# A change to a kernel

A Trainium2 kernel in raw Bass. Each change is traced through the code before it is run; then its result is given, and at the end why.

## The inputs

From the reference program:

~~~python
kernel_name = 'mk_gps_d1_gnn_r8_7035f7'
~~~

The reference program's inputs, by name, type and shape:

~~~text
x: float32 [6250, 256]
src: int32 [100000]
dst: int32 [100000]
edge_type_8: int32 [100000]
L0_gnn_bases: float32 [2, 30, 256, 256]
L0_gnn_coeffs: float32 [2, 8, 30]
L0_gnn_self_loops: float32 [2, 256, 256]
L0_mix_wq: float32 [256, 256]
L0_mix_bq: float32 [256]
L0_mix_wk: float32 [256, 256]
L0_mix_bk: float32 [256]
L0_mix_wv: float32 [256, 256]
L0_mix_bv: float32 [256]
L0_mix_wo: float32 [256, 256]
L0_mix_bo: float32 [256]
L0_ffn_router_w: float32 [32, 256]
L0_ffn_router_b: float32 [32]
L0_ffn_W1: float32 [32, 256, 64]
L0_ffn_b1: float32 [32, 64]
L0_ffn_W2: float32 [32, 64, 256]
L0_ffn_b2: float32 [32, 256]
~~~

## The kernel

This version passes the check below. Parts that the changes do not touch are left out, as marked.

~~~python
from contextlib import ExitStack
import numpy as np
import concourse.bass as bass
from concourse import mybir
F32 = mybir.dt.float32
F32R = mybir.dt.float32r
BF16 = mybir.dt.bfloat16
I32 = mybir.dt.int32
ALU = mybir.AluOpType
ACT = mybir.ActivationFunctionType
AX = mybir.AxisListType
ds = bass.ds
P = 128
N, D = 6250, 256
NB = -(-N // P)
NP = NB * P
LAST = N - (NB - 1) * P
H2 = D // P
# ... lines 19 to 21 left out
NBASE = 30
RW = R + 1
TPG = 4
NG = -(-NT // TPG)
# ... lines 26 to 38 stand in the diff
class Scope:
    def __init__(self, nc, ctx, tag):
        self.nc, self.ctx, self.tag = nc, ctx, tag
    def sb(self, name, shape, dt=F32):
        return self.ctx.enter_context(self.nc.sbuf_tensor(f"{self.tag}_{name}", shape, dt))
    def ps(self, name, shape, dt=F32):
        return self.ctx.enter_context(self.nc.psum_tensor(f"{self.tag}_{name}", shape, dt))
    def sem(self, name):
        return self.nc.alloc_semaphore(f"{self.tag}_{name}")
# ... lines 48 to 52 left out
class Shared:
    def __init__(self, nc, ctx):
        s = Scope(nc, ctx, "g")
        self.xT = s.sb("xT", [P, H2, NP])
# ... lines 57 to 60 left out
        self.iota = s.sb("iota", [P, P])
        self.ident = s.sb("ident", [P, P])
# ... lines 63 to 65 left out
        self.e_in, self.bi_out, self.bound_in, self.scattered = (s.sem(n) for n in ("e_in", "bi_out", "bound_in", "scattered"))
        self.landed = [[s.sem(f"landed{l}_{j}") for j in range(RG)] for l in range(2)]
        self.landed_back = [s.sem(f"landed_back{j}") for j in range(RG)]
        self.dve_own = s.sem("dve_own")
        self.xT_ps, self.xT_ok = s.sem("xT_ps"), s.sem("xT_ok")
        self.moved = [s.sem(f"moved{k}") for k in range(2)]
        self.agg_sems = {n: s.sem(n) for n in ("slot_ok", "groups_in", "gate", "ring_ok", "agg_ok", "agg_free",
                                               *(f"oh_ok{t}" for t in range(TPG)), *(f"oh_free{t}" for t in range(TPG)))}
        dram = lambda name, shape, dt: nc.dram_tensor(name, shape, dt).ap()
        self.table = [dram(f"table{l}", (NP * RW, D), F32) for l in range(2)]
# ... lines 76 to 83 stand in the diff
    IC = 8
    NS = D // 4 // IC
    HALVES = [slice(0, IC * D // 2), slice(IC * D // 2, IC * D)]
    with ExitStack() as ctx:
        s = Scope(nc, ctx, "pre")
# ... lines 89 to 91 left out
        st = s.sb("st", [P, 4, G])
# ... lines 93 to 96 left out
        before = s.sb("before", [P, NG - 1])
# ... lines 98 to 109 left out
        pT = s.ps("pT", [P, G, H2 * P])
        pw = s.ps("pw", [4 * R, IC * D])
        x_in, x_pad, io, const_ok = (s.sem(n) for n in ("x_in", "x_pad", "io", "const_ok"))
        e_in, bi_out, bound_in = g.e_in, g.bi_out, g.bound_in
        dve_own = g.dve_own
        var_ok, std_ok, xn_ok, xn_free = (s.sem(n) for n in ("var_ok", "std_ok", "xn_ok", "xn_free"))
        xT_ps, xT_psfree = s.sem("xT_ps"), s.sem("xT_psfree")
        bi_ok = s.sem("bi_ok")
        cf_zero, cf_in, bs_free, w_ps, w_psfree = (s.sem(n) for n in ("cf_zero", "cf_in", "bs_free", "w_ps", "w_psfree"))
        w_sb, w_out = s.sem("w_sb"), g.moved
        bs_in = [s.sem(f"bs_in{k}") for k in range(2)]
        bases = [a["L0_gnn_bases"][l].rearrange("b (q i) o -> q b (i o)", q=4) for l in range(2)]
        block = ctx.enter_context(nc.Block())
# ... lines 123 to 146 left out
            def load(l, c, k):
                take(eng, bs_free)
                for q in range(4):
                    eng.dma_start(bs[q * NBASE:(q + 1) * NBASE, k, :],
                                  bases[l][q, :, ds(c * (IC * D), IC * D)]).then_inc(bs_in[k], 16)
# ... lines 152 to 172 left out
            def seq(ins):
                ins.then_inc(dve_own, 1)
                take(eng, dve_own)
# ... lines 176 to 210 left out
        def _(eng):
            def weights(l, c, k):
                take(eng, bs_in[k], 64)
                for half in HALVES:
                    take(eng, w_psfree)
                    for n in range(half.start, half.stop, 512):
                        mm = nc.tensor.matmul(pw[:, n:n + 512], cf[:, l, :], bs[:, k, n:n + 512], start=True, stop=True)
                    mm.then_inc(w_ps, 1)
            def norm(c):
                take(eng, xn_ok)
                take(eng, xT_psfree)
                for j in range(G):
                    for h in range(H2):
                        mm = nc.tensor.transpose(pT[:, j, h * P:(h + 1) * P], xn[:, j, h * P:(h + 1) * P], g.ident[:, :])
                mm.then_inc(xT_ps, 1)
            eng.wait_ge(const_ok, 1)
            eng.wait_ge(cf_in, 128)
            steps(eng, weights, norm)
        @block.scalar
        def _(eng):
            def weights(l, c, k):
                take(eng, w_out[k], 64)
                for half in HALVES:
                    take(eng, w_ps)
                    nc.scalar.copy(wst[:, k, half], pw[:, half]).then_inc(w_sb, 1)
# ... lines 236 to 242 left out
            def norm(c):
                take(eng, var_ok)
                nc.scalar.activation(st[:, 3, :], st[:, 2, :], ACT.Sqrt).then_inc(std_ok, 1)
                take(eng, xT_ps)
                eng.sem_inc(xn_free, 1)
                for j in range(G):
                    ins = nc.scalar.copy(g.xT[:, :, ds(c * (G * P) + j * P, P)],
                                         pT[:, j, :].rearrange("p (h n) -> p h n", h=H2))
                ins.then_inc(xT_psfree, 1)
# ... lines 252 to 258 left out
def attention(nc, g, a):
    with ExitStack() as ctx:
# ... lines 261 to 270 left out
        kf = s.sb("kf", [P, 2, D])
        vb = s.sb("vb", [P, 2, H2, P + 2])
        mask = s.sb("mask", [P, P])
        kvd = s.sb("kvd", [P, H2, P])
# ... lines 275 to 281 stand in the diff
        p_ok, p_free, kt_ok, er_ok, kf_ok, kf_free = (s.sem(n) for n in ("p_ok", "p_free", "kt_ok", "er_ok", "kf_ok", "kf_free"))
        kv_done = s.sem("kv_done")
        row = lambda name: a[name].rearrange("(o d) -> o d", o=1).to_broadcast([P, D])
        mat = lambda name: a[name].rearrange("(h p) d -> p h d", p=P)
        with ExitStack() as c1:
            s1 = Scope(nc, c1, "att1")
# ... lines 288 to 291 left out
            def _(eng):
                eng.dma_start(wkv[:, :, 0:D], mat("L0_mix_wk")).then_inc(load, 16)
                eng.dma_start(wkv[:, :, D:2 * D], mat("L0_mix_wv")).then_inc(load, 16)
                eng.dma_start(bkv[:, 0:D], row("L0_mix_bk")).then_inc(load, 16)
                eng.dma_start(bkv[:, D:2 * D], row("L0_mix_bv")).then_inc(load, 16)
                eng.dma_start(wq[:, :, :], mat("L0_mix_wq")).then_inc(load, 16)
# ... lines 298 to 313 stand in the diff
                eng.sem_inc(cut_free, 2)
                with eng.Fori(0, NB // 2) as i:
                    copy(i * 2, 0)
                    copy(i * 2 + 1, 1)
                copy(NB - 1, 0)
            @block.tensor
            def _(eng):
                def project(b, k):
                    take(eng, p_free)
                    take(eng, cut_ok)
                    for h in range(H2):
                        mm = nc.tensor.matmul(pk[:, k, :], cut[:, k, h, :], wkv[:, h, :],
                                              start=(h == 0), stop=(h == H2 - 1))
                    mm.then_inc(p_ok, 1)
                def outer(k, first=False, last=False):
                    rows = LAST if last else P
                    take(eng, kf_ok)
                    for h in range(H2):
                        mm = nc.tensor.matmul(pkv[:, h, 0:P + 2], kf[0:rows, k, h * P:(h + 1) * P], vb[0:rows, k, h, :],
                                              start=first, stop=last, skip_group_check=True)
                    mm.then_inc(kv_done if last else kf_free, 1)
                eng.wait_ge(load, 128)
# ... lines 336 to 346 left out
            def _(eng):
                def seq(ins):
                    ins.then_inc(dve_own, 1)
                    take(eng, dve_own)
                def front(k):
# ... lines 352 to 354 left out
                    nc.vector.tensor_tensor(kt[:, k, :], pk[:, k, 0:D], bkv[:, 0:D], ALU.add).then_inc(kt_ok, 1)
                    nc.vector.tensor_tensor(vb[:, k, :, 0:P], pk[:, k, D:2 * D].rearrange("p (h n) -> p h n", h=H2),
                                            bkv[:, D:2 * D].rearrange("p (h n) -> p h n", h=H2), ALU.add).then_inc(p_free, 1)
                def back(k):
                    take(eng, er_ok)
                    nc.vector.scalar_tensor_tensor(out=kf[:, k, :], in0=ke[:, k, :], scalar=1.0, in1=kr[:, k, :],
                                                   op0=ALU.min, op1=ALU.add).then_inc(kf_ok, 1)
# ... lines 362 to 380 left out
            def _(eng):
                def block_k(k):
                    take(eng, kt_ok)
                    nc.scalar.activation(ke[:, k, :], kt[:, k, :], ACT.Exp)
                    nc.scalar.activation(kr[:, k, :], kt[:, k, :], ACT.Relu).then_inc(er_ok, 1)
                with eng.Fori(0, NB // 2):
                    block_k(0)
                    block_k(1)
                block_k(0)
        with ExitStack() as c2:
            queries_and_messages(nc, g, a, c2, wq, wo, bq, bo, kvd, ksd)
CHUNKS = [(n, min(n + 512, RW * D)) for n in range(0, RW * D, 512)]
# ... lines 393 to 400 left out
    def __init__(self, nc, s, g, l):
        self.nc, self.g, self.l = nc, g, l
        self.wr = s.sb("wr", [P, H2, RW, D])
        self.rows = s.sb("rows", [P, 2, RW * D])
        self.pm = s.ps("pm", [P, len(CHUNKS), 512])
        self.chunk_ok, self.chunk_free, self.rows_ok = s.sem("chunk_ok"), s.sem("chunk_free"), s.sem("rows_ok")
        self.stored = [s.sem(f"stored{k}") for k in range(2)]
    def multiply(self, eng, xT, first=0, end=len(CHUNKS)):
# ... lines 409 to 416 left out
    def multiply_split(self, eng, x, w, first=0, end=len(CHUNKS)):
# ... lines 418 to 425 left out
    def store(self, eng, b, k):
        take(eng, self.stored[k], 16)
        for n, (lo, hi) in enumerate(CHUNKS):
            take(eng, self.chunk_ok)
            ins = self.nc.scalar.copy(self.rows[:, k, lo:hi], self.pm[:, n, 0:hi - lo])
            ins.then_inc(self.chunk_free if hi < RW * D else self.rows_ok, 1)
        take(eng, self.rows_ok)
        eng.sem_inc(self.chunk_free, 1)
        eng.dma_start(table_rows(self.g, self.l, b), self.rows[:, k, :]).then_inc(self.stored[k], 16)
# ... lines 435 to 461 left out
    xb = s.sb("xb", [P, 2, D])
    ob = s.sb("ob", [P, 2, D])
# ... lines 464 to 466 left out
    dve_own = g.dve_own
    load, cut_ok, cut_free = s.sem("load"), s.sem("cut_ok"), s.sem("cut_free")
    high_ok, low_ok = s.sem("high_ok"), s.sem("low_ok")
    q_ok, q_free, qe_ok, qf_ok, nd_ok, oT_ok = (s.sem(n) for n in ("q_ok", "q_free", "qe_ok", "qf_ok", "nd_ok", "oT_ok"))
    o_ok, o_free, ob_ok, xb_free = (s.sem(n) for n in ("o_ok", "o_free", "ob_ok", "xb_free"))
    xb_in = [s.sem(f"xb_in{k}") for k in range(2)]
    ob_out = [s.sem(f"ob_out{k}") for k in range(2)]
    block = ctx.enter_context(nc.Block())
# ... lines 475 to 477 left out
        def load_x(b, k, rows=P):
            take(eng, xb_free)
            eng.dma_start(xb[0:rows, k, :], a["x"][ds(b * P, rows), :]).then_inc(xb_in[k], 16)
        def store(b, k):
            take(eng, ob_ok)
            eng.dma_start(g.base[ds(b * P, P), :], ob[:, k, :]).then_inc(ob_out[k], 16)
# ... lines 484 to 497 left out
    def _(eng):
        def step(b, k, prev):
            take(eng, cut_free)
            nc.gpsimd.tensor_copy(cut[:, k, :, :], g.xT[:, :, ds(b * P, P)]).then_inc(cut_ok, 1)
        eng.sem_inc(cut_free, 2)
        blocks_in_twos(eng, step)
# ... lines 504 to 554 left out
        def seq(ins):
            ins.then_inc(dve_own, 1)
            take(eng, dve_own)
# ... lines 558 to 604 left out
        self.oh = s.sb("oh", [P, TPG, P])
# ... lines 606 to 609 left out
        self.landed = g.landed[l]
        self.agg_ok, self.agg_free = sems["agg_ok"], sems["agg_free"]
        self.oh_ok = [sems[f"oh_ok{t}"] for t in range(TPG)]
# ... lines 613 to 694 left out
def gnn_first(nc, g, a):
    with ExitStack() as ctx:
# ... lines 697 to 701 left out
        xT = s.sb("xT", [P, H2, P])
        dm = s.sb("dm", [P, 1])
        pT = s.ps("pT", [P, 512])
        load, xn_ok, xn_free = (s.sem(n) for n in ("load", "xn_ok", "xn_free"))
        dve_own, xT_ps, xT_ok, own_in = g.dve_own, g.xT_ps, g.xT_ok, g.moved
        block = ctx.enter_context(nc.Block())
        @block.sync
        def _(eng):
            load_weights(eng, g, a, m.wr, 1, load)
            agg.count(eng)
        @block.gpsimd
        def _(eng):
            agg.gather(eng)
        @block.vector
        def _(eng):
            def seq(ins):
                ins.then_inc(dve_own, 1)
                take(eng, dve_own)
# ... lines 720 to 737 left out
        def _(eng):
            def step(b, k, prev):
# ... lines 740 to 744 left out
                for h in range(H2):
                    mm = nc.tensor.transpose(pT[:, h * P:(h + 1) * P], xn[:, h * P:(h + 1) * P], g.ident[:, :])
                mm.then_inc(xT_ps, 1)
            take(eng, agg.ring_ok)
            eng.wait_ge(load, 48)
# ... lines 750 to 754 left out
        def _(eng):
            def step(b, k, prev):
                rows = g.table[0][ds(b * (P * RW), P * RW), :].rearrange("(p r) d -> p r d", r=RW)
                eng.dma_start(own[:, k, :], rows[:, R, :]).then_inc(own_in[k], 16)
# ... lines 759 to 762 left out
                nc.scalar.copy(xT[:, :, :], pT[:, 0:D].rearrange("p (h n) -> p h n", h=H2)).then_inc(xT_ok, 1)
# ... lines 764 to 767 left out
def gnn_second(nc, g, a, r):
    with ExitStack() as ctx:
# ... lines 770 to 772 left out
        base = s.sb("base", [P, 2, D])
        sm = s.sb("sm", [P, D])
        xf = s.sb("xf", [P, 2, D])
        xfT = s.sb("xfT", [P, H2, P])
# ... lines 777 to 796 stand in the diff
            def seq(ins):
# ... lines 798 to 804 stand in the diff
                                                   in1=own[:, k, :], op0=ALU.mult, op1=ALU.add))
                eng.sem_inc(agg.agg_free, 1)
                take(eng, base_in[k], 16)
                seq(nc.vector.tensor_tensor(x2, sm[:, :], base[:, k, :], ALU.add))
# ... lines 809 to 827 stand in the diff
            def logits(k):
                take(eng, xf_ok)
                for h in range(H2):
                    mm = nc.tensor.transpose(pT[:, h * P:(h + 1) * P], xf[:, k, h * P:(h + 1) * P], g.ident[:, :])
                mm.then_inc(xT_ps, 1)
                take(eng, xfT_ok)
# ... lines 834 to 1156 stand in the diff
    padded = np.full((NTP * P,), fill, edges.dtype)
    padded[:NE] = edges
    return np.ascontiguousarray(padded.reshape(NTP, P).T)
def kernel(**inputs):
    import concourse.bacc as bacc
    from concourse.bass_utils import run_bass_kernel_spmd
    layout = dict(inputs)
    layout["src"] = by_partition(np.asarray(inputs["src"]), 0)
    layout["dst"] = by_partition(np.asarray(inputs["dst"]), PAD_DST)
    layout["edge_type_8"] = by_partition(np.asarray(inputs["edge_type_8"]), 0)
# ... lines 1167 to 1173 stand in the diff
        value = np.ascontiguousarray(value)
        arrays[f"in_{name}"] = value
        a[name] = nc.dram_tensor(f"in_{name}", value.shape, mybir.dt.from_np(value.dtype), kind="ExternalInput").ap()
    out = nc.dram_tensor("out", (N, D), F32, kind="ExternalOutput").ap()
    program(nc, a, out)
    result = run_bass_kernel_spmd(nc, [arrays], core_ids=[0])
    return result.results[0]["out"]
~~~

## The check

Each version is built for the chip and then run in the instruction-level simulator with its race detector on. The run must end, and the outputs must be finite and agree with the reference within bounds. A version can fail by a data race, a semaphore race, a deadlock, NaN or inf, wrong values, a read of memory that it has not written, or a refusal by the build. The simulator fills memory that was never written with NaN and refuses most reads of bytes that still belong to an earlier tile.

## Change 1, to the kernel above

~~~diff
--- before.py
+++ after.py
@@ -26,13 +26,14 @@
 NTP = NG * TPG
 RG = 8
 ROW = D + 4
+SKIP = 1 << 20
+XS = 8
 HD = 32
 E, HID = 32, 64
 MAXT = (NP + E * (P - 1)) // P
-TU = 4
 EPS = 1e-5
 PAD_DST = 8 * N
-assert MAXT % TU == 0
+assert MAXT % XS == 0
 def take(eng, sem, n=1):
     eng.wait_ge(sem, n)
     eng.sem_inc(sem, -n)
@@ -76,8 +77,7 @@
         self.wrel = dram("wrel", (2 * R, D * D), F32)
         self.bounds = dram("bounds", (P,), I32)
         self.base = dram("base", (NP, D), F32)
-        self.bucket = dram("bucket", ((MAXT + TU) * P, D), F32)
-        self.routed = dram("routed", (MAXT * P, D), F32)
+        self.bucket = dram("bucket", (MAXT * P, ROW), F32)
 def prepare(nc, g, a):
     G = 7
     NL = NB // G
@@ -275,7 +275,7 @@
         ksum = s.sb("ksum", [P, H2])
         ksd = s.sb("ksd", [P, H2, P])
         cut = s.sb("cut", [P, 2, H2, P])
-        zrow = s.sb("zrow", [P, D])
+        zrow = s.sb("zrow", [P, ROW])
         zrow_ok, zeroed = s.sem("zrow_ok"), s.sem("zeroed")
         cut_ok, cut_free = s.sem("cut_ok"), s.sem("cut_free")
         load, dve_own = s.sem("load"), g.dve_own
@@ -298,16 +298,16 @@
                 eng.dma_start(wo[:, :, :], mat("L0_mix_wo")).then_inc(load, 16)
                 eng.dma_start(bo[:, :], row("L0_mix_bo")).then_inc(load, 16)
                 eng.dma_start(bq[:, :], a["L0_mix_bq"]).then_inc(load, 16)
-                eng.wait_ge(zrow_ok, 1)
+                eng.wait_ge(zrow_ok, 2)
                 eng.dma_start(g.bucket.rearrange("(t p) d -> p t d", p=P),
-                              zrow[:, :].unsqueeze(1).to_broadcast([P, MAXT + TU, D])).then_inc(zeroed, 16)
-                eng.dma_start(g.routed[NB * P:MAXT * P, :].rearrange("(t p) d -> p t d", p=P),
-                              zrow[:, :].unsqueeze(1).to_broadcast([P, MAXT - NB, D])).then_inc(zeroed, 16)
-                eng.wait_ge(zeroed, 32)
+                              zrow[:, :].unsqueeze(1).to_broadcast([P, MAXT, ROW])).then_inc(zeroed, 16)
+                eng.wait_ge(zeroed, 16)
                 eng.wait_ge(load, 128)
             @block.gpsimd
             def _(eng):
                 nc.gpsimd.memset(zrow[:, :], 0.0).then_inc(zrow_ok, 1)
+                eng.wait_ge(zrow_ok, 1)
+                nc.gpsimd.memset(zrow[:, D:D + 1].bitcast(I32), SKIP).then_inc(zrow_ok, 1)
                 def copy(b, k):
                     take(eng, cut_free)
                     nc.gpsimd.tensor_copy(cut[:, k, :, :], g.xT[:, :, ds(b * P, P)]).then_inc(cut_ok, 1)
@@ -777,20 +777,27 @@
         rw = s.sb("rw", [P, H2, E])
         st = s.sb("st", [P, 12])
         eps = s.sb("eps", [P, 1])
+        rb = s.sb("rb", [P, E])
+        below = s.sb("below", [P, E])
+        lg = s.sb("lg", [P, E])
+        mx = s.sb("mx", [P, 2])
+        nodei = s.sb("nodei", [P, NB], I32)
         pT = s.ps("pT", [P, 512])
-        pl = s.ps("pl", [P, 512])
-        load, act_own = s.sem("load"), s.sem("act_own")
+        pl = s.ps("pl", [P, 2, 512])
+        load, node_ok = s.sem("load"), s.sem("node_ok")
         dve_own, xT_ps, xfT_ok, own_in = g.dve_own, g.xT_ps, g.xT_ok, g.moved
         var_ok, std_ok, xf_ok, xf_free = (s.sem(n) for n in ("var_ok", "std_ok", "xf_ok", "xf_free"))
-        xf_kept, lg_ok, lg_free = (s.sem(n) for n in ("xf_kept", "lg_ok", "lg_free"))
+        lg_ok, lg_free = s.sem("lg_ok"), s.sem("lg_free")
         base_in = [s.sem(f"base_in{k}") for k in range(2)]
         block = ctx.enter_context(nc.Block())
         @block.sync
         def _(eng):
             eng.dma_start(rw[:, :, :], a["L0_ffn_router_w"].rearrange("(h p) e -> p h e", p=P)).then_inc(load, 16)
+            eng.dma_start(rb[:, :], a["L0_ffn_router_b"].rearrange("(o d) -> o d", o=1).to_broadcast([P, E])).then_inc(load, 16)
             agg.count(eng)
         @block.gpsimd
         def _(eng):
+            eng.iota(nodei[:, :], [[P, NB]], base=0, channel_multiplier=1).then_inc(node_ok, 1)
             agg.gather(eng)
         @block.vector
         def _(eng):
@@ -798,7 +805,7 @@
                 ins.then_inc(dve_own, 1)
                 take(eng, dve_own)
             def finish(b, k):
-                x2 = r.x2[:, ds(b, 1), :].rearrange("p o d -> p (o d)")
+                x2 = r.x2[:, ds(b, 1), 0:D].rearrange("p o d -> p (o d)")
                 take(eng, agg.agg_ok)
                 take(eng, own_in[k], 16)
                 seq(nc.vector.scalar_tensor_tensor(out=sm[:, :], in0=agg.pagg[:, k, 0:D], scalar=g.dinv[:, ds(b, 1)],
@@ -809,19 +816,39 @@
                 seq(nc.vector.bn_stats(st[:, 0:6], x2))
                 nc.vector.bn_aggr(st[:, 6:8], st[:, 0:6]).then_inc(var_ok, 1)
                 take(eng, std_ok)
-                seq(nc.vector.reciprocal(st[:, 9:10], st[:, 8:9]))
-                take(eng, xf_free, 2)
-                seq(nc.vector.tensor_scalar(xf[:, k, :], x2, st[:, 6:7], st[:, 9:10], ALU.subtract, ALU.mult))
+                seq(nc.vector.reciprocal(st[:, 7:8], st[:, 8:9]))
+                take(eng, xf_free)
+                nc.vector.tensor_copy(r.x2[:, ds(b, 1), D + 1:D + 3], st[:, 6:8].unsqueeze(1))
+                seq(nc.vector.tensor_scalar(xf[:, k, :], x2, st[:, 6:7], st[:, 7:8], ALU.subtract, ALU.mult))
                 eng.sem_inc(xf_ok, 1)
-                eng.sem_inc(xf_kept, 1)
+            def choose(b, k):
+                take(eng, lg_ok)
+                seq(nc.vector.tensor_tensor(lg[:, :], pl[:, k, 0:E], rb[:, :], ALU.add))
+                eng.sem_inc(lg_free, 1)
+                seq(nc.vector.tensor_reduce(mx[:, 0:1], lg[:, :], AX.X, ALU.max))
+                seq(nc.vector.scalar_tensor_tensor(out=lg[:, :], in0=lg[:, :], scalar=mx[:, 0:1], in1=below[:, :],
+                                                   op0=ALU.is_equal, op1=ALU.mult))
+                seq(nc.vector.tensor_reduce(mx[:, 1:2], lg[:, :], AX.X, ALU.min))
+                seq(nc.vector.tensor_scalar(r.oh[:, ds(b * E, E)], below[:, :], mx[:, 1:2], None, ALU.is_equal))
+                seq(nc.vector.tensor_tensor(r.acc[:, ds(b * E + E, E)], r.acc[:, ds(b * E, E)], r.oh[:, ds(b * E, E)], ALU.add))
             def step(b, k, prev):
                 agg.onehots(eng, b, k, seq)
                 finish(b, k)
-            eng.sem_inc(xf_free, 4)
+                if prev:
+                    choose(b - 1, 1 - k)
+            eng.sem_inc(xf_free, 2)
+            eng.sem_inc(lg_free, 2)
             agg.begin(eng)
+            nc.vector.memset(r.acc[:, 0:E], 0.0)
+            nc.vector.memset(r.x2[:, :, D + 3:ROW], 0.0)
+            nc.vector.tensor_scalar(below[:, :], g.iota[:, 0:E], -float(E), None, ALU.add)
+            eng.wait_ge(node_ok, 1)
+            nc.vector.tensor_copy(r.x2[:, :, D:D + 1].bitcast(I32), nodei[:, :].unsqueeze(2))
             seq(nc.vector.memset(eps[:, :], EPS))
+            eng.wait_ge(load, 32)
             agg.first_pair(eng, seq)
             blocks_in_twos(eng, step)
+            choose(NB - 1, (NB - 1) % 2)
             agg.end(eng)
         @block.tensor
         def _(eng):
@@ -834,323 +861,225 @@
                 eng.sem_inc(xf_free, 1)
                 take(eng, lg_free)
                 for h in range(H2):
-                    mm = nc.tensor.matmul(pl[:, 0:E], xfT[:, h, :], rw[:, h, :], start=(h == 0), stop=(h == H2 - 1))
+                    mm = nc.tensor.matmul(pl[:, k, 0:E], xfT[:, h, :], rw[:, h, :], start=(h == 0), stop=(h == H2 - 1))
                 mm.then_inc(lg_ok, 1)
             def step(b, k, prev):
                 agg.sum(eng, b, k)
                 if prev:
                     logits(1 - k)
             take(eng, agg.ring_ok)
-            eng.wait_ge(load, 16)
+            eng.wait_ge(load, 32)
             blocks_in_twos(eng, step)
             logits((NB - 1) % 2)
             eng.sem_inc(agg.groups_in, -NG)
         @block.scalar
         def _(eng):
-            def logits(b):
+            def turned():
                 take(eng, xT_ps)
                 nc.scalar.copy(xfT[:, :, :], pT[:, 0:D].rearrange("p (h n) -> p h n", h=H2)).then_inc(xfT_ok, 1)
-                take(eng, lg_ok)
-                nc.scalar.copy(r.lg[:, ds(b * E, E)], pl[:, 0:E]).then_inc(lg_free, 1)
             def step(b, k, prev):
                 rows = g.table[1][ds(b * (P * RW), P * RW), :].rearrange("(p r) d -> p r d", r=RW)
                 eng.dma_start(own[:, k, :], rows[:, R, :]).then_inc(own_in[k], 16)
                 eng.dma_start(base[:, k, :], g.base[ds(b * P, P), :]).then_inc(base_in[k], 16)
                 if prev:
-                    logits(b - 1)
+                    turned()
                 take(eng, var_ok)
                 nc.scalar.activation(st[:, 8:9], st[:, 7:8], ACT.Sqrt, bias=eps[:, :]).then_inc(std_ok, 1)
-                take(eng, xf_kept)
-                nc.scalar.copy(r.xf[:, ds(b, 1), :].rearrange("p o d -> p (o d)"), xf[:, k, :]).then_inc(act_own, 1)
-                take(eng, act_own)
-                eng.sem_inc(xf_free, 1)
-            eng.sem_inc(lg_free, 1)
             blocks_in_twos(eng, step)
-            logits(NB - 1)
+            turned()
 class Routed:
-    def __init__(self, s, g):
-        self.x2 = s.sb("x2", [P, NB, D])
-        self.xf = g.xT[:, :, :].rearrange("p h n -> p (h n)").rearrange("p (b d) -> p b d", d=D)
-        self.lg = s.sb("lg", [P, NB * E])
+    def __init__(self, s):
+        self.x2 = s.sb("x2", [P, NB, ROW])
+        self.oh = s.sb("oh", [P, NB * E], BF16)
+        self.acc = s.sb("acc", [P, (NB + 1) * E], BF16)
 def experts(nc, g, a, r, out):
-    NTL = MAXT + TU
-    NR = 7
     with ExitStack() as ctx:
         s = Scope(nc, ctx, "exp")
-        w1 = s.sb("w1", [P, E, H2 * HID + 1])
-        b1 = s.sb("b1", [HID, E])
-        w2 = s.sb("w2", [HID + 1, E, D])
+        less = s.sb("less", [P, E, E])
+        rank = s.sb("rank", [P, NB * E])
+        tl = s.sb("tl", [1, MAXT, E])
         tri = s.sb("tri", [P, P], BF16)
         one = s.sb("one", [P, P], BF16)
         cnt = s.sb("cnt", [P, 4, E])
         cnti = s.sb("cnti", [P, 2, E], I32)
         pos = s.sb("pos", [P, NB])
         posi = s.sb("posi", [P, NB], I32)
-        te = s.sb("te", [1, NTL])
-        tei = s.sb("tei", [1, NTL], I32)
-        rounds = s.sb("rounds", [1, 1], I32)
-        rdf = s.sb("rdf", [1, 1])
-        xb = s.sb("xb", [P, TU, D])
-        xbT = s.sb("xbT", [P, 2, H2, P])
-        ws = s.sb("ws", [P, TU, H2 * HID + 1])
+        te = s.sb("te", [1, MAXT])
+        tei = s.sb("tei", [1, MAXT], I32)
+        xb = s.sb("xb", [P, XS, ROW])
+        w1 = s.sb("w1", [P, XS, H2 * HID + 1])
+        w2 = s.sb("w2", [HID + 1, XS, D])
+        xf = s.sb("xf", [P, 4, D])
+        xT = s.sb("xT", [P, 2, H2, P])
         hT = s.sb("hT", [HID + 1, 2, P])
-        yb = s.sb("yb", [P, 2, D])
-        one_ok, w_in, oh_ok, rank_ps, cnt_ps, pos_ok = (s.sem(n) for n in (
-            "one_ok", "w_in", "oh_ok", "rank_ps", "cnt_ps", "pos_ok"))
-        rb_in = g.moved[0]
-        dve_own, xT_ps, xT_ok = g.dve_own, g.xT_ps, g.xT_ok
-        scattered, landed = g.scattered, g.landed_back
-        xb_free = s.sem("xb_free")
-        ws_ok, ws_free, h_ps, h_ok, hT_free, y_ps, y_done, y_free, y_ok = (s.sem(n) for n in (
-            "ws_ok", "ws_free", "h_ps", "h_ok", "hT_free", "y_ps", "y_done", "y_free", "y_ok"))
-        xb_in = [s.sem(f"xb_in{k}") for k in range(TU)]
-        yb_out = [s.sem(f"yb_out{k}") for k in range(2)]
-        yg_in, yg_free, ob_ok = s.sem("yg_in"), s.sem("yg_free"), s.sem("ob_ok")
-        ob_out = [s.sem(f"ob_out{k}") for k in range(NR)]
-        with ExitStack() as c1:
-            s1 = Scope(nc, c1, "exp1")
-            less = s1.sb("less", [P, E, E])
-            rank = s1.sb("rank", [P, NB * E])
-            tl = s1.sb("tl", [1, NTL, E])
-            rb = s1.sb("rb", [P, E])
-            mx = s1.sb("mx", [P, NB])
-            oh = s1.sb("oh", [P, NB * E], BF16)
-            acc = s1.sb("acc", [P, (NB + 1) * E], BF16)
-            pr = s1.ps("pr", [P, 4, 512])
-            pc = s1.ps("pc", [P, 512])
-            block = c1.enter_context(nc.Block())
-            cuts = [(lo, min(lo + 512, NB * E)) for lo in range(0, NB * E, 512)]
-            @block.sync
-            def _(eng):
-                eng.dma_start(rb[:, :], a["L0_ffn_router_b"].rearrange("(o d) -> o d", o=1).to_broadcast([P, E])).then_inc(rb_in, 16)
+        psum = s.ps("psum", [P, 8, 512])
+        pr, pc = psum, psum
+        pT, ph, py = psum[:, 0:2, :], psum[0:HID, 2:4, :], psum[:, 4:6, :]
+        one_ok, cnt_ps, rank_ps, pos_ok, tiles_ok, ones_ok = (s.sem(n) for n in (
+            "one_ok", "cnt_ps", "rank_ps", "pos_ok", "tiles_ok", "ones_ok"))
+        dve_own, scattered = g.dve_own, g.scattered
+        xf_ok, xT_ps, xT_ok, h_ps, h_ok, y_ps, y_ok, bank_ok = (s.sem(n) for n in (
+            "xf_ok", "xT_ps", "xT_ok", "h_ps", "h_ok", "y_ps", "y_ok", "bank_ok"))
+        x_in = [s.sem(f"x_in{k}") for k in range(2)]
+        w_in = [s.sem(f"w_in{k}") for k in range(XS)]
+        landed = [s.sem(f"landed{k}") for k in range(XS)]
+        block = ctx.enter_context(nc.Block())
+        cuts = [(lo, min(lo + 512, NB * E)) for lo in range(0, NB * E, 512)]
+        HX = XS // 2
+        @block.sync
+        def _(eng):
+            eng.wait_ge(tiles_ok, 1)
+            for c in range(MAXT // HX):
+                _, chosen = nc.values_load_multi_w_load_instructions(
+                    tei[0:1, c * HX:(c + 1) * HX], engines=[eng.engine], min_val=0, max_val=E - 1,
+                    skip_runtime_bounds_check_because="the tile's expert is limited to E - 1 when it is made")
+                lo = c % 2 * HX
+                if c >= 2:
+                    for u in range(HX):
+                        eng.wait_ge(landed[lo + u], 16 * (c // 2))
+                for u in range(HX):
+                    e = chosen[u]
+                    eng.dma_start(w1[:, lo + u:lo + u + 1, :], a["ffn_first"][ds(e, 1), :, :].rearrange("e p n -> p e n")
+                                  ).then_inc(w_in[lo + u], 16)
+                    eng.dma_start(w2[:, lo + u:lo + u + 1, :], a["ffn_second"][ds(e, 1), :, :].rearrange("e p n -> p e n")
+                                  ).then_inc(w_in[lo + u], 16)
+                if c == 0:
+                    eng.wait_ge(scattered, 16 * NB)
+                eng.dma_start(xb[:, lo:lo + HX, :], g.bucket[c * HX * P:(c + 1) * HX * P, :].rearrange("(t p) d -> p t d", p=P)
+                              ).then_inc(x_in[c % 2], 16)
+            for k in range(XS):
+                eng.wait_ge(landed[k], 16 * (MAXT // XS))
+        @block.gpsimd
+        def _(eng):
+            nc.gpsimd.memset(one[:, :], 1.0).then_inc(one_ok, 1)
+            eng.wait_ge(one_ok, 1)
+            nc.gpsimd.affine_select(out=tri[:, :], in_=one[:, :], compare_op=ALU.is_gt, fill=0.0, base=0,
+                                    pattern=[[1, P]], channel_multiplier=-1).then_inc(one_ok, 1)
+            eng.wait_ge(pos_ok, 1)
+            for b in range(NB):
+                eng.indirect_dma_start(g.bucket[:, :], bass.IndirectOffsetOnAxis(ap=posi[:, b:b + 1], axis=0),
+                                       r.x2[:, b, :], None).then_inc(scattered, 16)
+            for t in range(MAXT):
+                eng.wait_ge(y_ok, t + 1)
+                eng.indirect_dma_start(out[:, :], bass.IndirectOffsetOnAxis(ap=xb[:, t % XS, D:D + 1].bitcast(I32), axis=0),
+                                       xb[:, t % XS, 0:D], None, bounds_check=N - 1, oob_is_err=False
+                                       ).then_inc(landed[t % XS], 16)
+        @block.tensor
+        def _(eng):
+            def turn(t):
+                if t >= 2:
+                    eng.wait_ge(xT_ok, t - 1)
+                eng.wait_ge(xf_ok, t + 1)
                 for h in range(H2):
-                    eng.dma_start(w1[:, :, h * HID:(h + 1) * HID],
-                                  a["L0_ffn_W1"][:, h * P:(h + 1) * P, :].rearrange("e p n -> p e n")).then_inc(w_in, 16)
-                eng.dma_start(b1[:, :], a["L0_ffn_b1"]).then_inc(w_in, 16)
-                eng.dma_start(w2[0:HID, :, :], a["L0_ffn_W2"].rearrange("e n d -> n e d")).then_inc(w_in, 16)
-                eng.dma_start(w2[HID:HID + 1, :, :], a["L0_ffn_b2"].rearrange("(o e) d -> o e d", o=1)).then_inc(w_in, 16)
-            @block.gpsimd
-            def _(eng):
-                nc.gpsimd.memset(one[:, :], 1.0).then_inc(one_ok, 1)
-                eng.wait_ge(one_ok, 1)
-                nc.gpsimd.affine_select(out=tri[:, :], in_=one[:, :], compare_op=ALU.is_gt, fill=0.0, base=0,
-                                        pattern=[[1, P]], channel_multiplier=-1).then_inc(one_ok, 1)
-                eng.wait_ge(pos_ok, 1)
-                for b in range(NB):
-                    eng.indirect_dma_start(g.bucket[:, :], bass.IndirectOffsetOnAxis(ap=posi[:, b:b + 1], axis=0),
-                                           r.xf[:, b, :], None).then_inc(scattered, 16)
-                eng.wait_ge(scattered, 16 * NB)
-            @block.tensor
-            def _(eng):
-                eng.wait_ge(one_ok, 2)
-                eng.wait_ge(oh_ok, 1)
-                nc.tensor.matmul(pc[:, 0:E], one[:, :], acc[:, NB * E:(NB + 1) * E], start=True, stop=True).then_inc(cnt_ps, 1)
-                for n, (lo, hi) in enumerate(cuts):
-                    nc.tensor.matmul(pr[:, n, 0:hi - lo], tri[:, :], oh[:, lo:hi], start=True, stop=False)
-                    mm = nc.tensor.matmul(pr[:, n, 0:hi - lo], one[:, :], acc[:, lo:hi], start=False, stop=True)
-                mm.then_inc(rank_ps, 1)
-            @block.vector
-            def _(eng):
-                def seq(ins):
-                    ins.then_inc(dve_own, 1)
-                    take(eng, dve_own)
-                nc.vector.memset(w1[HID:P, :, H2 * HID:], 0.0)
-                nc.vector.memset(hT[HID:HID + 1, :, :], 1.0)
-                row = g.iota[:, 0:E]
-                seq(nc.vector.tensor_tensor(less[:, :, :], row.unsqueeze(1).to_broadcast([P, E, E]),
-                                            row.unsqueeze(2).to_broadcast([P, E, E]), ALU.is_lt))
-                lg = r.lg[:, :].rearrange("p (b e) -> p b e", e=E)
-                most = mx[:, :].unsqueeze(2).to_broadcast([P, NB, E])
-                eng.wait_ge(rb_in, 16)
-                seq(nc.vector.tensor_tensor(lg, lg, rb[:, :].unsqueeze(1).to_broadcast([P, NB, E]), ALU.add))
-                seq(nc.vector.tensor_reduce(mx[:, :], lg, AX.X, ALU.max))
-                seq(nc.vector.tensor_tensor(lg, lg, most, ALU.is_equal))
-                seq(nc.vector.scalar_tensor_tensor(out=lg, in0=lg, scalar=-2.0 * E,
-                                                   in1=row.unsqueeze(1).to_broadcast([P, NB, E]), op0=ALU.mult, op1=ALU.add))
-                seq(nc.vector.tensor_reduce(mx[:, :], lg, AX.X, ALU.min))
-                seq(nc.vector.tensor_tensor(oh[:, :].rearrange("p (b e) -> p b e", e=E), lg, most, ALU.is_equal))
-                seq(nc.vector.memset(acc[:, 0:E], 0.0))
-                for b in range(NB):
-                    seq(nc.vector.tensor_tensor(acc[:, (b + 1) * E:(b + 2) * E], acc[:, b * E:(b + 1) * E],
-                                                oh[:, b * E:(b + 1) * E], ALU.add))
-                eng.sem_inc(oh_ok, 1)
-                take(eng, cnt_ps)
-                seq(nc.vector.tensor_scalar(cnt[:, 0, :], pc[:, 0:E], float(P - 1), None, ALU.add))
-                seq(nc.vector.tensor_copy(cnti[:, 0, :], cnt[:, 0, :]))
-                seq(nc.vector.tensor_scalar(cnti[:, 1, :], cnti[:, 0, :], 7, None, ALU.logical_shift_right))
-                seq(nc.vector.tensor_copy(cnt[:, 1, :], cnti[:, 1, :]))
-                seq(nc.vector.tensor_tensor(less[:, :, :], less[:, :, :], cnt[:, 1, :].unsqueeze(1).to_broadcast([P, E, E]),
-                                            ALU.mult))
-                seq(nc.vector.tensor_reduce(cnt[:, 2, :], less[:, :, :], AX.X, ALU.add))
-                seq(nc.vector.tensor_scalar(cnt[:, 3, :], cnt[:, 2, :], float(P), None, ALU.mult))
-                take(eng, rank_ps)
-                for n, (lo, hi) in enumerate(cuts):
-                    w = (hi - lo) // E
-                    ins = nc.vector.tensor_tensor(rank[:, lo:hi].rearrange("p (b e) -> p b e", e=E),
-                                                  pr[:, n, 0:hi - lo].rearrange("p (b e) -> p b e", e=E),
-                                                  cnt[:, 3, :].unsqueeze(1).to_broadcast([P, w, E]), ALU.add)
-                seq(ins)
-                seq(nc.vector.tensor_tensor(rank[:, :], rank[:, :], oh[:, :], ALU.mult))
-                seq(nc.vector.tensor_reduce(pos[:, :], rank[:, :].rearrange("p (b e) -> p b e", e=E), AX.X, ALU.add))
-                nc.vector.tensor_copy(posi[:, :], pos[:, :]).then_inc(pos_ok, 1)
-                seq(nc.vector.tensor_tensor(cnt[:, 0, :], cnt[:, 1, :], cnt[:, 2, :], ALU.add))
-                seq(nc.vector.tensor_tensor(tl[:, :, :], cnt[0:1, 0, :].unsqueeze(1).to_broadcast([1, NTL, E]),
-                                            g.iota[0:1, 0:NTL].unsqueeze(2).to_broadcast([1, NTL, E]), ALU.is_le))
-                seq(nc.vector.tensor_reduce(te[:, :], tl[:, :, :], AX.X, ALU.add))
-                seq(nc.vector.tensor_scalar(tei[:, :], te[:, :], float(E - 1), None, ALU.min))
-                seq(nc.vector.tensor_scalar(rdf[:, :], cnt[0:1, 0, E - 1:E], float(TU - 1), None, ALU.add))
-                seq(nc.vector.tensor_copy(rounds[:, :], rdf[:, :]))
-                seq(nc.vector.tensor_scalar(rounds[:, :], rounds[:, :], 2, None, ALU.logical_shift_right))
-                eng.wait_ge(w_in, 80)
-                nc.vector.tensor_copy(w1[0:HID, :, H2 * HID:], b1[:, :].unsqueeze(2))
-        with ExitStack() as c2:
-            s2 = Scope(nc, c2, "exp2")
-            pT = s2.ps("pT", [P, 2, 512])
-            ph = s2.ps("ph", [HID, 2, 512])
-            py = s2.ps("py", [P, 2, 512])
-            block = c2.enter_context(nc.Block())
-            def stages(eng, ahead, middle, back):
-                n = eng.value_load(rounds[0:1, 0:1], min_val=1, max_val=MAXT // TU)
-                ahead(0, 0)
-                ahead(1, 1)
-                middle(0, 0)
-                with eng.Fori(0, n) as i:
-                    for u in range(TU):
-                        ahead(i * TU + u + 2, (u + 2) % TU)
-                        middle(i * TU + u + 1, (u + 1) % TU)
-                        back(i * TU + u, u)
-            def nothing(t, u):
-                pass
-            def expert(eng, t):
-                return eng.value_load(tei[0:1, ds(t, 1)], min_val=0, max_val=E - 1)
-            @block.sync
-            def _(eng):
-                def load(t, u):
-                    take(eng, xb_free)
-                    eng.dma_start(xb[:, u, :], g.bucket[ds(t * P, P), :]).then_inc(xb_in[u], 16)
-                n = eng.value_load(rounds[0:1, 0:1], min_val=1, max_val=MAXT // TU)
-                eng.sem_inc(xb_free, TU)
-                for u in range(TU):
-                    load(u, u)
-                with eng.Fori(0, n) as i:
-                    for u in range(TU):
-                        load(i * TU + u + TU, u)
-                        take(eng, y_ok)
-                        eng.dma_start(g.routed[ds((i * TU + u) * P, P), :], yb[:, u % 2, :]).then_inc(yb_out[u % 2], 16)
-                for u in range(2, TU):
-                    eng.wait_ge(xb_in[u], 16)
-            @block.gpsimd
-            def _(eng):
-                def weights(t, u):
-                    e = expert(eng, t)
-                    take(eng, ws_free)
-                    nc.gpsimd.tensor_copy(ws[:, u, :].unsqueeze(1), w1[:, ds(e, 1), :]).then_inc(ws_ok, 1)
-                eng.sem_inc(ws_free, TU)
-                stages(eng, nothing, weights, nothing)
-            @block.tensor
-            def _(eng):
-                def ahead(t, u):
-                    take(eng, xb_in[u], 16)
-                    for h in range(H2):
-                        mm = nc.tensor.transpose(pT[:, u % 2, h * P:(h + 1) * P], xb[:, u, h * P:(h + 1) * P], g.ident[:, :])
-                    mm.then_inc(xT_ps, 1)
-                def middle(t, u):
-                    k = u % 2
-                    take(eng, ws_ok)
-                    take(eng, xT_ok)
-                    for h in range(H2):
-                        mm = nc.tensor.matmul(ph[:, k, 0:P], ws[:, u, h * HID:(h + 1) * HID], xbT[:, k, h, :],
-                                              start=(h == 0), stop=(h == H2 - 1))
-                    mm.then_inc(h_ps, 1)
-                def back(t, u):
-                    k = u % 2
-                    e = expert(eng, t)
-                    take(eng, h_ok)
-                    eng.sem_inc(ws_free, 1)
-                    take(eng, y_free)
-                    nc.tensor.matmul(py[:, k, 0:D], hT[:, k, :], w2[:, ds(e, 1), :].rearrange("p o d -> p (o d)"),
-                                     start=True, stop=True).then_inc(y_ps, 1)
-                stages(eng, ahead, middle, back)
-            @block.scalar
-            def _(eng):
-                def ahead(t, u):
-                    take(eng, xT_ps)
-                    eng.sem_inc(xb_free, 1)
-                    nc.scalar.copy(xbT[:, u % 2, :, :], pT[:, u % 2, 0:D].rearrange("p (h n) -> p h n", h=H2)).then_inc(xT_ok, 1)
-                def middle(t, u):
-                    take(eng, h_ps)
-                    take(eng, hT_free)
-                    k = u % 2
-                    nc.scalar.activation(hT[0:HID, k, :], ph[:, k, 0:P], ACT.Relu,
-                                         bias=ws[0:HID, u, H2 * HID:]).then_inc(h_ok, 1)
-                stages(eng, ahead, middle, nothing)
-            @block.vector
-            def _(eng):
-                def back(t, u):
-                    take(eng, y_ps)
-                    eng.sem_inc(hT_free, 1)
-                    take(eng, yb_out[u % 2], 16)
-                    nc.vector.tensor_scalar(yb[:, u % 2, :], py[:, u % 2, 0:D], 0.0, None, ALU.max).then_inc(y_done, 1)
-                    take(eng, y_done)
-                    eng.sem_inc(y_free, 1)
-                    eng.sem_inc(y_ok, 1)
-                eng.sem_inc(hT_free, 2)
-                eng.sem_inc(y_free, 2)
-                for k in range(2):
-                    eng.sem_inc(yb_out[k], 16)
-                stages(eng, nothing, nothing, back)
-                for k in range(2):
-                    eng.wait_ge(yb_out[k], 16)
-        with ExitStack() as c3:
-            s3 = Scope(nc, c3, "exp3")
-            yg = s3.sb("yg", [P, NR, D])
-            ob = s3.sb("ob", [P, NR, D])
-            block = c3.enter_context(nc.Block())
-            @block.sync
-            def _(eng):
-                with eng.Fori(0, NB // NR) as i:
-                    for j in range(NR):
-                        eng.wait_ge(landed[j], i * 16 + 16)
-                        eng.sem_inc(yg_in, 1)
-            @block.gpsimd
-            def _(eng):
-                for b in range(NB):
-                    if b >= NR:
-                        take(eng, yg_free)
-                    eng.indirect_dma_start(yg[:, b % NR, :], None, g.routed[:, :],
-                                           bass.IndirectOffsetOnAxis(ap=posi[:, b:b + 1], axis=0)
-                                           ).then_inc(landed[b % NR], 16)
-            @block.vector
-            def _(eng):
-                for j in range(NR):
-                    eng.sem_inc(ob_out[j], 16)
-                with eng.Fori(0, NB // NR) as i:
-                    for j in range(NR):
-                        take(eng, yg_in)
-                        take(eng, ob_out[j], 16)
-                        nc.vector.tensor_tensor(ob[:, j, :].unsqueeze(1), yg[:, j, :].unsqueeze(1), r.x2[:, ds(i * NR + j, 1), :],
-                                                ALU.add).then_inc(ob_ok, 1)
-            @block.scalar
-            def _(eng):
-                def store(b, j, rows=P):
-                    take(eng, ob_ok)
-                    eng.sem_inc(yg_free, 1)
-                    eng.dma_start(out[ds(b * P, rows), :], ob[0:rows, j, :]).then_inc(ob_out[j], 16)
-                with eng.Fori(0, NB // NR - 1) as i:
-                    for j in range(NR):
-                        store(i * NR + j, j)
-                for j in range(NR):
-                    b = NB - NR + j
-                    store(b, j, LAST if b == NB - 1 else P)
-                for j in range(NR):
-                    eng.wait_ge(ob_out[j], 16)
+                    mm = nc.tensor.transpose(pT[:, t % 2, h * P:(h + 1) * P], xf[:, t % 4, h * P:(h + 1) * P], g.ident[:, :])
+                mm.then_inc(xT_ps, 1)
+            def hidden(t):
+                u = t % XS
+                eng.wait_ge(w_in[u], 32 * (t // XS + 1))
+                if t >= 2:
+                    eng.wait_ge(h_ok, t - 1)
+                eng.wait_ge(xT_ok, t + 1)
+                for h in range(H2):
+                    mm = nc.tensor.matmul(ph[:, t % 2, 0:P], w1[:, u, h * HID:(h + 1) * HID], xT[:, t % 2, h, :],
+                                          start=(h == 0), stop=(h == H2 - 1))
+                mm.then_inc(h_ps, 1)
+            def result(t):
+                if t >= 2:
+                    eng.wait_ge(y_ok, t - 1)
+                eng.wait_ge(h_ok, t + 1)
+                nc.tensor.matmul(py[:, t % 2, 0:D], hT[:, t % 2, :], w2[:, t % XS, :], start=True, stop=True).then_inc(y_ps, 1)
+            eng.wait_ge(one_ok, 2)
+            nc.tensor.matmul(pc[:, 4, 0:E], one[:, :], r.acc[:, NB * E:(NB + 1) * E], start=True, stop=True).then_inc(cnt_ps, 1)
+            for n, (lo, hi) in enumerate(cuts):
+                nc.tensor.matmul(pr[:, n, 0:hi - lo], tri[:, :], r.oh[:, lo:hi], start=True, stop=False)
+                mm = nc.tensor.matmul(pr[:, n, 0:hi - lo], one[:, :], r.acc[:, lo:hi], start=False, stop=True)
+            mm.then_inc(rank_ps, 1)
+            eng.wait_ge(bank_ok, 1)
+            for t in range(MAXT + 2):
+                if t < MAXT:
+                    turn(t)
+                if 1 <= t <= MAXT:
+                    hidden(t - 1)
+                if t >= 2:
+                    result(t - 2)
+        @block.vector
+        def _(eng):
+            V = nc.vector
+            def seq(ins):
+                ins.then_inc(dve_own, 1)
+                take(eng, dve_own)
+            def norm(t):
+                if t % HX == 0:
+                    eng.wait_ge(x_in[t // HX % 2], 16 * (t // XS + 1))
+                if t >= 4:
+                    eng.wait_ge(xT_ps, t - 3)
+                x = xb[:, t % XS, :]
+                V.tensor_scalar(xf[:, t % 4, :], x[:, 0:D], x[:, D + 1:D + 2], x[:, D + 2:D + 3],
+                                ALU.subtract, ALU.mult).then_inc(xf_ok, 1)
+            def result(t):
+                eng.wait_ge(y_ps, t + 1)
+                x = xb[:, t % XS, 0:D]
+                V.scalar_tensor_tensor(out=x, in0=py[:, t % 2, 0:D], scalar=0.0, in1=x, op0=ALU.max, op1=ALU.add).then_inc(y_ok, 1)
+            row = g.iota[:, 0:E]
+            V.memset(hT[HID:HID + 1, :, :], 1.0).then_inc(ones_ok, 1)
+            seq(V.tensor_tensor(less[:, :, :], row.unsqueeze(1).to_broadcast([P, E, E]),
+                                row.unsqueeze(2).to_broadcast([P, E, E]), ALU.is_lt))
+            eng.wait_ge(cnt_ps, 1)
+            seq(V.tensor_scalar(cnt[:, 0, :], pc[:, 4, 0:E], float(P - 1), None, ALU.add))
+            seq(V.tensor_copy(cnti[:, 0, :], cnt[:, 0, :]))
+            seq(V.tensor_scalar(cnti[:, 1, :], cnti[:, 0, :], 7, None, ALU.logical_shift_right))
+            seq(V.tensor_copy(cnt[:, 1, :], cnti[:, 1, :]))
+            seq(V.tensor_tensor(less[:, :, :], less[:, :, :], cnt[:, 1, :].unsqueeze(1).to_broadcast([P, E, E]), ALU.mult))
+            seq(V.tensor_reduce(cnt[:, 2, :], less[:, :, :], AX.X, ALU.add))
+            seq(V.tensor_scalar(cnt[:, 3, :], cnt[:, 2, :], float(P), None, ALU.mult))
+            eng.wait_ge(rank_ps, 1)
+            for n, (lo, hi) in enumerate(cuts):
+                w = (hi - lo) // E
+                ins = V.tensor_tensor(rank[:, lo:hi].rearrange("p (b e) -> p b e", e=E),
+                                      pr[:, n, 0:hi - lo].rearrange("p (b e) -> p b e", e=E),
+                                      cnt[:, 3, :].unsqueeze(1).to_broadcast([P, w, E]), ALU.add)
+            seq(ins)
+            eng.sem_inc(bank_ok, 1)
+            seq(V.tensor_tensor(rank[:, :], rank[:, :], r.oh[:, :], ALU.mult))
+            seq(V.tensor_reduce(pos[:, :], rank[:, :].rearrange("p (b e) -> p b e", e=E), AX.X, ALU.add))
+            V.tensor_copy(posi[:, :], pos[:, :]).then_inc(pos_ok, 1)
+            seq(V.tensor_tensor(cnt[:, 0, :], cnt[:, 1, :], cnt[:, 2, :], ALU.add))
+            seq(V.tensor_tensor(tl[:, :, :], cnt[0:1, 0, :].unsqueeze(1).to_broadcast([1, MAXT, E]),
+                                g.iota[0:1, 0:MAXT].unsqueeze(2).to_broadcast([1, MAXT, E]), ALU.is_le))
+            seq(V.tensor_reduce(te[:, :], tl[:, :, :], AX.X, ALU.add))
+            V.tensor_scalar(tei[:, :], te[:, :], float(E - 1), None, ALU.min).then_inc(tiles_ok, 1)
+            for t in range(3):
+                norm(t)
+            for t in range(MAXT):
+                if t + 3 < MAXT:
+                    norm(t + 3)
+                result(t)
+        @block.scalar
+        def _(eng):
+            def turned(t):
+                eng.wait_ge(xT_ps, t + 1)
+                if t >= 2:
+                    eng.wait_ge(h_ps, t - 1)
+                nc.scalar.copy(xT[:, t % 2, :, :], pT[:, t % 2, 0:D].rearrange("p (h n) -> p h n", h=H2)).then_inc(xT_ok, 1)
+            def hidden(t):
+                if t >= 2:
+                    eng.wait_ge(y_ps, t - 1)
+                eng.wait_ge(h_ps, t + 1)
+                nc.scalar.activation(hT[0:HID, t % 2, :], ph[:, t % 2, 0:P], ACT.Relu,
+                                     bias=w1[0:HID, t % XS, H2 * HID:]).then_inc(h_ok, 1)
+            eng.wait_ge(ones_ok, 1)
+            for t in range(MAXT + 1):
+                if t < MAXT:
+                    turned(t)
+                if t >= 1:
+                    hidden(t - 1)
 def program(nc, a, out):
     with ExitStack() as ctx:
         g = Shared(nc, ctx)
         prepare(nc, g, a)
         attention(nc, g, a)
         gnn_first(nc, g, a)
-        r = Routed(Scope(nc, ctx, "rt"), g)
+        r = Routed(Scope(nc, ctx, "rt"))
         gnn_second(nc, g, a, r)
         experts(nc, g, a, r, out)
 def by_partition(edges, fill):
@@ -1167,7 +1096,11 @@
     layout["L0_gnn_coeffs"] = np.asarray(inputs["L0_gnn_coeffs"]).transpose(0, 2, 1)
     layout["L0_mix_bq"] = np.asarray(inputs["L0_mix_bq"]).reshape(H2, P).T
     layout["L0_ffn_router_w"] = np.asarray(inputs["L0_ffn_router_w"]).T
-    layout["L0_ffn_b1"] = np.asarray(inputs["L0_ffn_b1"]).T
+    first = np.zeros((E, P, H2 * HID + 1), np.float32)
+    first[:, :, :H2 * HID] = np.asarray(layout.pop("L0_ffn_W1")).reshape(E, H2, P, HID).transpose(0, 2, 1, 3).reshape(E, P, H2 * HID)
+    first[:, :HID, H2 * HID] = np.asarray(layout.pop("L0_ffn_b1"))
+    layout["ffn_first"] = first
+    layout["ffn_second"] = np.concatenate([np.asarray(layout.pop("L0_ffn_W2")), np.asarray(layout.pop("L0_ffn_b2"))[:, None, :]], 1)
     nc = bacc.Bacc("TRN2", target_bir_lowering=False, num_devices=1)
     arrays, a = {}, {}
     for name, value in layout.items():
~~~

### Trace

1. Hunks in order.
 - Constants: `SKIP`, `XS = 8`; `TU` goes.
 - `bucket` becomes (MAXT*P, ROW); `routed` goes.
 - `zrow` is [P, ROW], with an int32 `SKIP` in column D.
 - `gnn_second`: new `rb`, `below`, `lg`, `mx`, `nodei`; `pl` has two banks; `node_ok` is new; `act_own` and `xf_kept` go; `choose` is new on Vector; the Scalar copies of xf and logits go.
 - `Routed`: `x2` rows of ROW, plus bf16 `oh` and `acc`.
 - `experts`: one block, weights fetched per tile, eight-slot `xb/w1/w2`, one 8-bank `psum`, a final scatter into `out`.
 - Host: `ffn_first`, `ffn_second`.

2. Sizes. NB = 49, NP = 6272, MAXT = (6272 + 4064)//128 = 80, and 80 % 8 = 0. HX = 4 gives 20 chunks. ROW = 260. The sum of ceil(count/128) over 32 experts is at most 80, so every `posi` is below 10240 and fits `bucket`.

3. `zrow`. GpSimd memsets all 260 columns, waits for 1, then writes column D as int32 2^20 and brings `zrow_ok` to 2. Sync waits for 2. Unused bucket rows then hold x = 0, mean 0, rstd 0, index 2^20: finite, and beyond `bounds_check=N-1`. The `zeroed` wait of 16 matches the one DMA left.

4. Who writes columns D to D+3 of `r.x2` before `r.x2[:, b, :]` is scattered? D gets `nodei` = b*128 + p (iota pattern `[[P, NB]]`, at most 6271, exact in fp32). D+1:D+3 get `st[:, 6:8]`. D+3 gets the memset. 0:D comes from `seq(... x2, sm, base ...)`. All 260 are written. Pad nodes 6250 to 6271 carry indices above 6249, so they are dropped.

5. `st`. `bn_aggr` writes 6:8 and raises `var_ok`; Scalar reads 7, writes 8 and raises `std_ok`. Vector then overwrites 7 with the reciprocal. Does that race with Scalar's read? `take(eng, std_ok)` precedes it. The reciprocal is under `seq`, so the copy and the `tensor_scalar` after it see finished bytes. The copy has no wait of its own, but the `seq` right behind it, on a strict FIFO engine, precedes the next `bn_aggr`.

6. Removing `xf_kept` takes a wait from Scalar. Can `own[:, k]` be refilled while block b-2 is still being read? Scalar's step b-1 takes `var_ok` of b-1, raised after finish(b-2) and after b-1's own reads. The same covers `base`. `xf_free` starts at 2 and gains one per logits, so finish(b) needs logits(b-2), the last reader of that slot.

7. `choose`. Step b: PE does sum(b), then logits(b-1) into `pl[:, 1-k]`; Vector does finish(b), then choose(b-1, 1-k), the same bank. `lg_free` starts at 2; logits(j) needs choose(j-2), which Vector ran at its step j-1. Scalar's `turned()` for b-1 stands before the sqrt of b and needs xf of b-1 and PE's sum(b) ahead of logits(b-1), whose one-hots Vector makes before finish(b). No cycle. Tail: logits(0), `turned()`, choose(48, 0) agree. Two banks keep Vector's read away from PE's write; the Trainium skill's PSUM page makes the collision a matter of bank and quadrant.

8. Values in `choose`: `below` = e - 32; (lg == max) * below is negative at maxima and 0 elsewhere; the minimum names the first maximum; `oh` = (below == min). `acc` slot b+1 = slot b + oh, at most 49, exact in bf16. Each dependent pair is under `seq`. `rb` is read after `load` reaches 32 from two DMAs. `acc[:, 0:E]` and `below` are set before the loop, with `seq` instructions between.

9. Experts' PSUM. Cuts of 1568 columns give banks 0 to 3; the count takes bank 4. Later pT uses 0-1, ph 2-3, py 4-5. Could turn(0) overwrite ranks still being read? PE waits for `bank_ok`, raised after `seq(ins)` on the last rank add, and the bank-4 read is earlier still. While Vector reads bank 4, PE writes 0 to 3 only.

10. Sync, chunks by hand. c=0: slots 0-3, eight weight DMAs, `scattered` ≥ 784, then `xb`. c=1: slots 4-7. c=2: `landed[0..3]` ≥ 16. c=19: lo = 4, `landed[4..7]` ≥ 144, nine scatters each. Final 160. Two DMAs share `w_in[u]`; PE waits for 32*(t//8+1), both in full. Could the next round fill the count? It is issued only after `landed`, which follows y_ok(t), and so PE's wait. The `x_in` counts are 16 per c%2, and norm(8) wants 32 on `x_in[0]`: agrees.

11. Does Vector block before it frees a slot? norm(8) runs in iteration 5, with results 0 to 4 done; chunk 2 needs tiles 0 to 3. Generally norm(4c) at iteration 4c-3 has results up to 4c-4 and needs 4c-5. It closes with a tile to spare.

12. Ring reuse. norm(t) waits for xT_ps ≥ t-3, turn(t-4) finished with slot t%4. turn(t) waits for xT_ok ≥ t-1; `turned(t)` for h_ps ≥ t-1; hidden on PE for h_ok ≥ t-1; hidden on Scalar for y_ps ≥ t-1; result on PE for y_ok ≥ t-1. Each is the finished count of tile t-2. PE order turn(t), hidden(t-1), result(t-2) matches Scalar's turned(t), hidden(t-1); Vector has three norms ahead. The last trip, t = 81, runs result(79) with h_ok = 80.

13. Scalar's bias read of `w1` has no `w_in` wait; `h_ps` comes from the matmul behind PE's wait. Row 64 of `hT` is set before `ones_ok`, taken by Scalar before any `h_ok`.

14. Output scatter. GpSimd waits for y_ok ≥ t+1; result t writes columns 0:D in place, while the index column is untouched and loaded before norm(t). Reloading needs `landed` in full, the completion the Trainium skill's DMA page asks for. Real node rows are unique and together cover 6250 rows, so unordered scatters hit disjoint rows of `out`.

15. Host: W1 (E,256,64) becomes (E,P,h,n), matching `w1[:, u, h*HID:...]`; b1 sits in column 128; w2 with b2 is (E,65,256), as loaded.

16. Space and names. Experts' tensors total about 51 KB beside `r` at 57 KB and g.xT at 50 KB, with the resident 49 KB weights gone. Experts' semaphores: 32 before, 6+8+2+8+8 = 32 after. The argument forms of `values_load_multi_w_load_instructions` and `bounds_check` cannot be settled from the printed lines.

17. Forecast. No fault survives. The riskiest access is the reload of `xb` against the in-place result and its scatter, closed by `eng.wait_ge(landed[lo + u], 16 * (c // 2))`. The residue is builder behaviour around the multi-value load and out-of-range indices. A pass is expected.

Verdict before the run: it passes the check (chance of passing: 82 in 100).

### Result

The version passed the check.

## Why change 1 passed

A near version read memory that it had not written, or went out of bounds:

~~~text
RuntimeError: Attempt to read data for sbuf tensor rt_x2 (id: 78) accessed memory that's potentially conflicting with
  - gnn0_wr (line 44, 
~~~

From that version to this one:

~~~diff
--- before.py
+++ after.py
@@ -841,4 +841,5 @@
             agg.begin(eng)
             nc.vector.memset(r.acc[:, 0:E], 0.0)
+            nc.vector.memset(r.x2[:, :, D + 3:ROW], 0.0)
             nc.vector.tensor_scalar(below[:, :], g.iota[:, 0:E], -float(E), None, ALU.add)
             eng.wait_ge(node_ok, 1)
~~~

The easiest place to break was the padding of the widened `r.x2`. Its rows have `ROW` = 260 columns. In `finish`, columns 0 to 255 get the node values and `D + 1:D + 3` (257, 258) get the statistics; `nodei` fills column 256. Only `nc.vector.memset(r.x2[:, :, D + 3:ROW], 0.0)` writes column 259. The scatter in `experts` takes the whole row as its source, `r.x2[:, b, :]`, so it reads column 259 too.

The near version lacks just that memset. Its message names a read of `rt_x2` that conflicts with `gnn0_wr`, a tensor of the first graph layer whose bytes `x2` now occupies. The message does not print the reading instruction; it is likely this scatter. The deciding rule, that most reads of bytes that still belong to an earlier tile are refused, comes from the check and the message.

No printed consumer uses column 259: `norm` takes 0 to 255, 257 and 258, and the output scatter takes its index from 256. On a chip the stale column would likely be copied unused (not run).

The reload of `xb`, `w1` and `w2` slots is held by `eng.wait_ge(landed[lo + u], 16 * (c // 2))`, which counts completed output scatters. The Trainium skill's DMA page makes the full count the proof of completion.

The trace in hindsight. The forecast was right. Step 4 decided it: it assigned a writer to every one of the 260 columns and gave D+3 to the memset, the very line the near version lacks. Steps 10 to 12 and 14 close the slot reuse; their counts recompute, among them 144 for chunk 19 and 160 at the end. Step 17 ranked the `xb` reload as riskiest, while the near run shows the padding column was the one a single missing line exposes. The pass settles step 16's doubt about whether the build accepts the multi-value load and `bounds_check`, and in the simulator that the out-of-range indices do no damage. Step 7's `sum(b)` rests partly on left-out `agg` code.

To carry over. When a change widens a row and a DMA then moves the whole row, list a writer for every column, padding included, before the first whole-row read. A column that no later code uses still counts as read by the checker.
